# A change to a kernel

A Trainium2 kernel in Tile for eight cores. Each change is traced through the code before it is run; then its result is given, and at the end why.

## The inputs

From the reference program:

~~~python
kernel_name = 'mk_adj_preln_d1_adj_128_a03a24'
_drawn_inputs = setup_float32
def setup_float32(seed: int = 0):
    np.random.seed(seed)
    _w = jnp.asarray
    def _rec_inputs():
        import jax
        import jax.numpy as jnp
        _gk = jax.random.key(0)
        x = -0.000929 + 1 * jax.random.normal(jax.random.fold_in(_gk, 1), (8192, 128), jnp.float32)
        _a = jax.random.bernoulli(jax.random.fold_in(_gk, 2), 0.000976562, (8192, 8192))
        _a = jnp.logical_or(_a, jnp.eye(8192, dtype=bool))
        _af = _a.astype(jnp.float32)
        _af = _af * jax.random.uniform(jax.random.fold_in(_gk, 3), (8192, 8192), jnp.float32, 0.05, 1e+09)
        adj = _af
        return x, adj
    x, adj = _rec_inputs()
    def _L0_gnn_setup():
        import jax, jax.numpy as jnp
        import numpy as np
        N, F_IN, F_OUT, H = (8192, 128, 128, 4)
        NEG = -1000000000.0
        key = jax.random.key(0)
        k1, k2, k3, k4, k5 = jax.random.split(key, 5)
        x = jax.random.normal(k1, (N, F_IN), dtype=jnp.float32)
        edge = jax.random.uniform(k2, (N, N)) < 0.05
        mask = jnp.where(edge, 0.0, NEG).astype(jnp.float32)
        def xavier(k, shape, fan_in, fan_out):
            lim = float(np.sqrt(6.0 / (fan_in + fan_out)))
            return jax.random.uniform(k, shape, minval=-lim, maxval=lim, dtype=jnp.float32)
        W = xavier(k3, (H, F_IN, F_OUT), F_IN, F_OUT)
        a_src = xavier(k4, (H, F_OUT), F_OUT, 1)
        a_tgt = xavier(k5, (H, F_OUT), F_OUT, 1)
        return {'x': x, 'mask': mask, 'W': W, 'a_src': a_src, 'a_tgt': a_tgt}
    _L0_gnn_all = _L0_gnn_setup()
    _L0_gnn_in = {k: v for k, v in _L0_gnn_all.items() if k in ('W', 'a_src', 'a_tgt', )}
    del _L0_gnn_all
    return {
        "x": x,
        "adj": adj,
        "L0_gnn_W": _L0_gnn_in["W"],
        "L0_gnn_a_src": _L0_gnn_in["a_src"],
        "L0_gnn_a_tgt": _L0_gnn_in["a_tgt"],
    }
def setup_float32(seed=0):
    import zlib
    import numpy as np
    out = dict(_drawn_inputs(seed))
    spreads = {}
    factors = {}
    for name, (base, spread) in spreads.items():
        noise = np.random.default_rng([zlib.crc32(name.encode()), seed]).standard_normal(out[name].shape)
        drawn = base * np.exp(spread * noise) if base else spread * noise
        out[name] = jnp.asarray(drawn.astype(out[name].dtype))
    for name, factor in factors.items():
        out[name] = (out[name] * factor).astype(out[name].dtype)
    return out
def setup_inputs():
    return {k: jnp.asarray(v).astype(jnp.bfloat16) for k, v in setup_float32(0).items()}
~~~

## The kernel

This version passes the check below.

~~~python
from contextlib import ExitStack
from concourse import mybir, masks
import concourse.bass as bass
from concourse.kernels.custom_comms.mesh import tile_mesh_allgather_device
dt = mybir.dt
AF = mybir.ActivationFunctionType
ALU = mybir.AluOpType
AX = mybir.AxisListType
GROUPS = [list(range(8))]
NC = 8
RT = 8
H = 4
BW = 112
SW = 64
def input_shard_spec():
    rows = ("core_a", "core_b", "hbm")
    return {"x": (rows, None), "adj": (rows, None)}
SIZES = ((8,) * 8, (16,) * 4, (16,) * 4, (16, 16, 16, 8, 4, 2, 2))
LAG = 6
NMAX = 16
def is_v(h, j):
    return (j * 3) % 10 >= 3
def kernel(tc, ins, outs):
    nc = tc.nc
    f32, bf, f16 = dt.float32, dt.bfloat16, dt.float16
    x, adj = ins["x"], ins["adj"]
    Wd, asd, atd = ins["L0_gnn_W"], ins["L0_gnn_a_src"], ins["L0_gnn_a_tgt"]
    out = outs[0]
    with (
        tc.sbuf_pool(name="const", bufs=1) as cp,
        tc.sbuf_pool(name="work", bufs=2) as wp,
        tc.psum_pool(name="xps", bufs=3) as xp,
        tc.psum_pool(name="accps", bufs=1) as accp,
        ExitStack() as stack,
    ):
        prostack = ExitStack()
        pr = prostack.enter_context(tc.sbuf_pool(name="pro", bufs=1))
        xj = pr.tile([128, RT, 128], bf, name="xj")
        xo = cp.tile([128, RT, 128], bf, name="xo")
        wsb = cp.tile([128, H, 128], bf, name="wsb")
        abc = pr.tile([128, 2 * H, 128], bf, name="abc")
        nc.sync.dma_start(out=xj[:], in_=x[:, :].rearrange("(b p) f -> p b f", p=128))
        nc.scalar.dma_start(out=wsb[:], in_=Wd[:, :, :].rearrange("h f o -> f h o"))
        nc.scalar.dma_start(out=abc[:, 0:H, :], in_=asd[:, :].unsqueeze(0).to_broadcast([128, H, 128]))
        nc.scalar.dma_start(out=abc[:, H:2 * H, :], in_=atd[:, :].unsqueeze(0).to_broadcast([128, H, 128]))
        nc.sync.dma_start(out=xo[:], in_=x[:, :].rearrange("(p b) f -> p b f", p=128))
        adjt = [cp.tile([128, 10, 1024], bf, name=f"adj{k}") for k in range(2)]
        def load_adj(g):
            t = adjt[g % 2]
            c = g % NC
            cols = slice(c * 1024, c * 1024 + 1024)
            for hf in range(2):
                r0 = hf * 512
                nc.sync.dma_start(
                    out=t[0:BW, hf * 5:hf * 5 + 4, :],
                    in_=adj[r0:r0 + 448, cols].rearrange("(b p) j -> p b j", p=BW),
                )
                nc.sync.dma_start(out=t[0:SW, hf * 5 + 4, :], in_=adj[r0 + 448:r0 + 512, cols])
            return t
        idf = pr.tile([128, 128], f32, name="idf")
        idb = cp.tile([128, 128], bf, name="idb")
        idh = cp.tile([128, 128], f16, name="idh")
        ones = pr.tile([128, 128], f32, name="ones")
        masks.make_identity(nc, idf[:])
        nc.vector.tensor_copy(out=idb[:], in_=idf[:])
        nc.vector.tensor_copy(out=idh[:], in_=idf[:])
        nc.vector.memset(ones[:], 1.0)
        onesb = pr.tile([1, 1024], bf, name="onesb")
        nc.vector.memset(onesb[:], 1.0)
        for k in range(2):
            nc.scalar.dma_start(out=adjt[k][BW:BW + 1, :, :], in_=onesb[:].unsqueeze(1).to_broadcast([1, 10, 1024]))
            for q in (4, 9):
                nc.scalar.dma_start(out=adjt[k][SW:SW + 1, q, :], in_=onesb[:])
        aug = cp.tile([128, H, 2, 512], bf, name="aug")
        nc.gpsimd.memset(aug[:], 0.0)
        nc.gpsimd.tensor_copy(
            out=aug[0:BW, :, :, 0:448].rearrange("p h s (b k) -> p (h s) b k", b=4),
            in_=idb[0:BW, 0:BW].unsqueeze(1).unsqueeze(1).to_broadcast([BW, 2 * H, 4, BW]),
        )
        nc.gpsimd.tensor_copy(
            out=aug[0:SW, :, :, 448:512].rearrange("p h s k -> p (h s) k"),
            in_=idb[0:SW, 0:SW].unsqueeze(1).to_broadcast([SW, 2 * H, SW]),
        )
        hpay = cp.tile([128, 1024], bf, name="hpay")
        stpay = cp.tile([128, 64], f32, name="stpay")
        pay0 = hpay[:]
        bst = pr.tile([128, RT, 6], f32, name="bst")
        mv = pr.tile([128, RT, 2], f32, name="mv")
        rstd = pr.tile([128, RT], f32, name="rstd")
        hn = pr.tile([128, RT, 128], bf, name="hn")
        for b in range(RT):
            nc.vector.bn_stats(out=bst[:, b, :], in_=xj[:, b, :])
        for b in range(RT):
            nc.vector.bn_aggr(out=mv[:, b, :], in_=bst[:, b, :])
        nc.vector.tensor_scalar(out=rstd[:], in0=mv[:, :, 1], scalar1=1e-5, scalar2=None, op0=ALU.add)
        nc.scalar.activation(rstd[:], rstd[:], AF.Sqrt)
        nc.vector.reciprocal(out=rstd[:], in_=rstd[:])
        warm = pr.tile([128, 1], f32, name="warm")
        nc.scalar.activation(warm[:], rstd[:, 0:1], AF.Exp, scale=0.0)
        for b in range(RT):
            nc.vector.tensor_scalar(out=hn[:, b, :], in0=xj[:, b, :], scalar1=mv[:, b, 0:1], scalar2=rstd[:, b:b + 1], op0=ALU.subtract, op1=ALU.mult)
        nc.vector.tensor_scalar(out=pay0, in0=hn[:].rearrange("p b f -> p (b f)"), scalar1=0.0, scalar2=None, op0=ALU.max)
        prod = pr.tile([128, H, 128], f32, name="prod")
        wst = pr.tile([128, 2 * H], f32, name="wst")
        wstb = pr.tile([128, 2 * H], bf, name="wstb")
        for k in range(2):
            nc.vector.tensor_tensor(out=prod[:], in0=wsb[:], in1=abc[:, k * H:(k + 1) * H, :], op=ALU.mult)
            nc.vector.tensor_reduce(out=wst[:, k * H:(k + 1) * H], in_=prod[:], op=ALU.add, axis=AX.X)
        nc.vector.tensor_copy(out=wstb[:], in_=wst[:])
        wrep = cp.tile([128, H, 128], bf, name="wrep")
        nc.vector.tensor_copy(out=wrep[:], in_=wst[:, 0:H].unsqueeze(2).to_broadcast([128, H, 128]))
        hT = cp.tile([128, 1024], bf, name="hT")
        hTp = xp.tile([128, 1024], bf, name="X")
        for b in range(RT):
            nc.tensor.transpose(hTp[:, b * 128:b * 128 + 128], pay0[:, b * 128:b * 128 + 128], idb[:])
        nc.vector.tensor_copy(out=hT[:], in_=hTp[:])
        stp = xp.tile([128, RT, 2 * H], f32, name="X")
        for b in range(RT):
            nc.tensor.matmul(stp[:, b, :], hT[:, b * 128:b * 128 + 128], wstb[:], start=(b == 0), stop=True, skip_group_check=True)
        nc.vector.tensor_copy(out=stpay[:], in_=stp[:].rearrange("p b k -> p (b k)"))
        all0 = cp.tile([128, NC, 1024], bf, name="all0")
        allst = cp.tile([128, NC, 64], f32, name="allst")
        tile_mesh_allgather_device(tc, allst[:], stpay[:], "R p f -> S p R f", replica_groups=GROUPS, stream="st")
        tile_mesh_allgather_device(tc, all0[:], hpay[:], "R p f -> S p R f", replica_groups=GROUPS, stream="h")
        s08 = cp.tile([128, H, 1024], f16, name="s08")
        smx = cp.tile([128, H], f32, name="smx")
        def score_row(h):
            sp = xp.tile([128, 1024], f32, name="X")
            for hf in range(2):
                nc.tensor.matmul(sp[:, hf * 512:hf * 512 + 512], wrep[:, h, :], hT[:, hf * 512:hf * 512 + 512])
            srow = wp.tile([1, 2, 512], bf, name="srow")
            nc.vector.tensor_scalar(out=srow[0:1, :, :].rearrange("p s k -> p (s k)"), in0=sp[0:1, :], scalar1=0.2, scalar2=None, op0=ALU.mult)
            nc.scalar.activation(s08[:, h, :], sp[:], AF.Copy, scale=0.8)
            nc.vector.tensor_reduce(out=smx[:, h:h + 1], in_=sp[:], op=ALU.max, axis=AX.X)
            nc.sync.dma_start(out=aug[BW:BW + 1, h, :, 0:448], in_=srow[:, :, 0:448])
            nc.sync.dma_start(out=aug[SW:SW + 1, h, :, 448:512], in_=srow[:, :, 448:512])
        score_row(0)
        NJ = NC * RT
        nthr = cp.tile([128, H, NJ], f32, name="nthr")
        base = cp.tile([128, H, NJ], f32, name="base")
        def thresholds(c0, c1, h):
            n = (c1 - c0) * RT
            js = slice(c0 * RT, c1 * RT)
            tcol = allst[:, c0:c1, :].rearrange("p r (b k) -> p r b k", k=2 * H)[:, :, :, H + h]
            zt = wp.tile([128, NC, RT], f32, name="zt", bufs=1)
            z = zt[:, c0:c1, :]
            nv = nthr[:, h, js].rearrange("p (r b) -> p r b", b=RT)
            bv = base[:, h, js].rearrange("p (r b) -> p r b", b=RT)
            nc.vector.tensor_scalar(out=nv, in0=tcol, scalar1=-0.8, scalar2=None, op0=ALU.mult)
            nc.vector.tensor_scalar(out=z, in0=tcol, scalar1=smx[:, h:h + 1], scalar2=None, op0=ALU.add)
            nc.vector.scalar_tensor_tensor(out=z, in0=z, scalar=0.2, in1=z, op0=ALU.mult, op1=ALU.max)
            nc.vector.tensor_tensor(out=bv, in0=tcol, in1=z, op=ALU.subtract)
        thresholds(0, 1, 0)
        prostack.close()
        wtp = stack.enter_context(tc.sbuf_pool(name="wts", bufs=34, reuse_waits="tile"))
        amax = cp.tile([128, NJ], f32, name="amax")
        racc = cp.tile([128, 1024], f32, name="racc")
        def col_max(g, t):
            c = g % NC
            t1 = wp.tile([128, 4, 1024], bf, name="t1", bufs=1)
            nc.vector.tensor_tensor(out=t1[0:BW], in0=t[0:BW, 0:4, :], in1=t[0:BW, 5:9, :], op=ALU.max)
            nc.vector.tensor_tensor(out=t1[0:BW, 0:2, :], in0=t1[0:BW, 0:2, :], in1=t1[0:BW, 2:4, :], op=ALU.max)
            nc.vector.tensor_tensor(out=t1[0:BW, 0, :], in0=t1[0:BW, 0, :], in1=t1[0:BW, 1, :], op=ALU.max)
            for k in (4, 9):
                nc.vector.tensor_tensor(out=t1[0:SW, 0, :], in0=t1[0:SW, 0, :], in1=t[0:SW, k, :], op=ALU.max)
            tp = xp.tile([128, RT, BW], bf, name="X")
            for b in range(RT):
                nc.tensor.transpose(tp[:, b, :], t1[0:BW, 0, b * 128:b * 128 + 128], idb[0:BW, 0:BW])
            js = slice(c * RT, c * RT + RT)
            nc.vector.tensor_reduce(out=amax[:, js], in_=tp[:], op=ALU.max, axis=AX.X)
        def open_group(h, j0, n):
            js = slice(j0, j0 + n)
            bias = wp.tile([128, NMAX], f32, name="bias")
            pay = wp.tile([128, 2, n], f32, name="pay")
            nc.vector.tensor_tensor(out=bias[:, 0:n], in0=base[:, h, js], in1=amax[:, js], op=ALU.subtract)
            nc.vector.tensor_tensor(out=pay[:, 0, :], in0=amax[:, js], in1=base[:, h, js], op=ALU.subtract)
            return bias, pay
        def tile_y(h, j):
            y = wp.tile([128, 1024], f16, name="y", bufs=3)
            nc.vector.tensor_scalar(out=y[:], in0=s08[:, h, :], scalar1=nthr[:, h, j:j + 1], scalar2=None, op0=ALU.max)
            return y
        def tile_w(h, j, t, q, bias, pay, y):
            jt = j % RT
            w = wtp.tile([128, 1024], bf, name="w")
            X = xp.tile([128, 1024], f32, name="X")
            if y is not None:
                for hf in range(2):
                    nc.tensor.matmul(X[:, hf * 512:hf * 512 + 512], idh[:], y[:, hf * 512:hf * 512 + 512], start=True, stop=True, skip_group_check=True)
            for hf in range(2):
                for b in range(5):
                    k, n = (BW + 1, BW) if b < 4 else (SW + 1, SW)
                    o = hf * 512 + b * BW
                    nc.tensor.matmul(
                        X[:, o:o + n], t[0:k, hf * 5 + b, jt * 128:jt * 128 + 128], aug[0:k, h, hf, b * BW:b * BW + n],
                        start=(y is None and b == 0), stop=True, skip_group_check=True,
                    )
            src = X
            if y is None:
                src = wp.tile([128, 1024], f32, name="xv", bufs=2)
                nc.vector.scalar_tensor_tensor(out=src[:], in0=s08[:, h, :], scalar=nthr[:, h, j:j + 1], in1=X[:], op0=ALU.max, op1=ALU.add)
            nc.scalar.activation(w[:], src[:], AF.Exp, bias=bias[:, q:q + 1], accum_out=pay[:, 1, q:q + 1])
            return w
        def send(n, pay):
            ev = wp.tile([128, NC, 2, n], f32, name="ev")
            tile_mesh_allgather_device(
                tc, ev[:].rearrange("p r k q -> p r (k q)"), pay[:].rearrange("p k a -> p (k a)"),
                "R p f -> S p R f", replica_groups=GROUPS, stream="l",
            )
            return ev
        def receive(j0, n, pay, ev):
            mx = wp.tile([128, NMAX], f32, name="mx")
            d = wp.tile([128, NC + 1, NMAX], f32, name="d")
            el = wp.tile([128, NC, NMAX], f32, name="el")
            lg = wp.tile([128, NMAX], f32, name="lg")
            cc = wp.tile([128, NMAX], f32, name="cc")
            hc = wp.tile([128, NMAX, 128], bf, name="hc")
            nc.vector.tensor_reduce(out=mx[:, 0:n], in_=ev[:, :, 0, :].rearrange("p r q -> p q r"), op=ALU.max, axis=AX.X)
            nc.vector.tensor_tensor(out=d[:, 0:NC, 0:n], in0=ev[:, :, 0, :], in1=mx[:, 0:n].unsqueeze(1).to_broadcast([128, NC, n]), op=ALU.subtract)
            nc.vector.tensor_tensor(out=d[:, NC, 0:n], in0=pay[:, 0, :], in1=mx[:, 0:n], op=ALU.subtract)
            nc.scalar.activation(d[:, :, 0:n], d[:, :, 0:n], AF.Exp)
            nc.vector.tensor_tensor(out=el[:, :, 0:n], in0=d[:, 0:NC, 0:n], in1=ev[:, :, 1, :], op=ALU.mult)
            nc.vector.tensor_reduce(out=lg[:, 0:n], in_=el[:, :, 0:n].rearrange("p r q -> p q r"), op=ALU.add, axis=AX.X)
            nc.vector.reciprocal(out=lg[:, 0:n], in_=lg[:, 0:n])
            nc.vector.tensor_tensor(out=cc[:, 0:n], in0=lg[:, 0:n], in1=d[:, NC, 0:n], op=ALU.mult)
            for q in range(n):
                c, jt = divmod(j0 + q, RT)
                eng = nc.gpsimd if n > 4 else nc.vector
                eng.tensor_scalar(
                    out=hc[:, q, :], in0=all0[:, c, jt * 128:jt * 128 + 128],
                    scalar1=cc[:, q:q + 1], scalar2=1.0, op0=ALU.mult, op1=ALU.mult,
                )
            return hc
        acc = {}
        def main(h, j, hcq, w):
            if h not in acc:
                acc[h] = accp.tile([128, 1024], f32, name="acc")
            for hf in range(2):
                nc.tensor.matmul(
                    acc[h][:, hf * 512:hf * 512 + 512], hcq, w[:, hf * 512:hf * 512 + 512],
                    start=(j == 0), stop=(j == NJ - 1),
                )
        def finish(h):
            z = wp.tile([128, 1024], bf, name="z", bufs=1)
            nc.vector.tensor_copy(out=z[:], in_=acc[h][:])
            v = xp.tile([128, RT, 128], f32, name="X")
            for b in range(RT):
                zb = z[:].rearrange("f (p b) -> f b p", b=RT)
                hb = hT[:].rearrange("f (p b) -> f b p", b=RT)
                nc.tensor.matmul(v[:, b, :], zb[:, b, :], wsb[:, h, :], start=(b % 4 == 0), stop=True, skip_group_check=True)
                nc.tensor.matmul(v[:, b, :], hb[:, b, :], idb[:], start=False, stop=True, skip_group_check=True)
            vf = v[:].rearrange("p b o -> p (b o)")
            mn = wp.tile([128, 1024], f32, name="mn", bufs=1)
            nc.vector.tensor_scalar(out=mn[:], in0=vf, scalar1=0.0, scalar2=None, op0=ALU.min)
            nc.scalar.activation(mn[:], mn[:], AF.Exp)
            if h == 0:
                nc.vector.scalar_tensor_tensor(out=racc[:], in0=vf, scalar=0.0, in1=mn[:], op0=ALU.max, op1=ALU.add)
            else:
                nc.vector.scalar_tensor_tensor(out=mn[:], in0=vf, scalar=0.0, in1=mn[:], op0=ALU.max, op1=ALU.add)
                nc.vector.tensor_tensor(out=racc[:], in0=racc[:], in1=mn[:], op=ALU.add)
        groups = []
        for h in range(H):
            j0 = 0
            for n in SIZES[h]:
                groups.append((h, j0, n))
                j0 += n
        order = [(h, j) for h in range(H) for j in range(NJ)]
        at = {0: load_adj(0), 1: load_adj(1)}
        col_max(0, at[0])
        todo = []
        pend = None
        ys = {}
        def want_y(k):
            if k < len(order) and not is_v(*order[k]):
                ys[k] = tile_y(*order[k])
        for k in range(2):
            want_y(k)
        k = 0
        for gi, (h, j0, n) in enumerate(groups):
            bias, pay = open_group(h, j0, n)
            ws = []
            for q in range(n):
                j = j0 + q
                g = h * NC + j // RT
                lag = min(LAG, n - 1)
                if pend is not None and q == lag:
                    ph, pj, pn, ppay, pev, pws = pend
                    hc = receive(pj, pn, ppay, pev)
                    todo += [(ph, pj + i, hc[:, i, :], pws[i]) for i in range(pn)]
                    pend = None
                want_y(k + 2)
                ws.append(tile_w(h, j, at[g], q, bias, pay, ys.pop(k, None)))
                for _ in range(-(-len(todo) // (n - q)) if q >= lag else 0):
                    main(*todo.pop(0))
                if j % RT == RT - 1 and g + 2 < H * NC:
                    at[g + 2] = load_adj(g + 2)
                if j % RT == 3 and h == 0 and g + 1 < NC:
                    if g == 0:
                        thresholds(1, NC, 0)
                    col_max(g + 1, at[g + 1])
                if h + 1 < H and j == 40:
                    score_row(h + 1)
                    thresholds(0, NC, h + 1)
                k += 1
            if h > 0 and j0 == 0:
                finish(h - 1)
            pend = (h, j0, n, pay, send(n, pay), ws)
        ph, pj, pn, ppay, pev, pws = pend
        hc = receive(pj, pn, ppay, pev)
        for i in range(pn):
            main(ph, pj + i, hc[:, i, :], pws[i])
        finish(H - 1)
        stack.close()
        fp = stack.enter_context(tc.sbuf_pool(name="finp", bufs=1, reuse_waits="tile"))
        res = cp.tile([128, 1024], bf, name="res")
        nc.vector.tensor_scalar(out=racc[:], in0=racc[:], scalar1=0.25, scalar2=-1.0, op0=ALU.mult, op1=ALU.add)
        nc.vector.tensor_tensor(out=res[:], in0=racc[:], in1=xo[:].rearrange("p b f -> p (b f)"), op=ALU.add)
        fin = fp.tile([128, NC, 1024], bf, name="fin")
        tile_mesh_allgather_device(tc, fin[:], res[:], "R p f -> S p R f", replica_groups=GROUPS)
        nc.sync.dma_start(out=out[:, :].rearrange("(r p b) f -> p r (b f)", r=NC, p=128), in_=fin[:])
~~~

## The check

Each version is built for the chip and then run in the instruction-level simulator with its race detector on. The run must end, and the outputs must be finite and agree with the reference within bounds. A version can fail by a data race, a semaphore race, a deadlock, NaN or inf, wrong values, a read of memory that it has not written, or a refusal by the build. The simulator fills memory that was never written with NaN and refuses most reads of bytes that still belong to an earlier tile. Tile gives a tile its slot at its first write; tiles of one tag take their slots in the order in which the code first writes them, while other ready work may be reordered; a deadlock over slots is found when the kernel is built.

## Change 1, to the kernel above

~~~diff
--- before.py
+++ after.py
@@ -15,11 +15,14 @@
 def input_shard_spec():
     rows = ("core_a", "core_b", "hbm")
     return {"x": (rows, None), "adj": (rows, None)}
-SIZES = ((8,) * 8, (16,) * 4, (16,) * 4, (16, 16, 16, 8, 4, 2, 2))
-LAG = 6
+SIZES = ((8,) * 8, (16,) * 4, (16,) * 4, (16, 16, 16, 8, 4, 4))
+SEND = 3
+RECV = 8
 NMAX = 16
-def is_v(h, j):
-    return (j * 3) % 10 >= 3
+BIG = 6.0e4
+KINDS = ("PQVQPQVQVQPQVQQV", "VPVVVQVPVVVVVPVV")
+def kind(h, j):
+    return KINDS[min(h, 1)][j % 16]
 def kernel(tc, ins, outs):
     nc = tc.nc
     f32, bf, f16 = dt.float32, dt.bfloat16, dt.float16
@@ -122,16 +125,17 @@
         allst = cp.tile([128, NC, 64], f32, name="allst")
         tile_mesh_allgather_device(tc, allst[:], stpay[:], "R p f -> S p R f", replica_groups=GROUPS, stream="st")
         tile_mesh_allgather_device(tc, all0[:], hpay[:], "R p f -> S p R f", replica_groups=GROUPS, stream="h")
-        s08 = cp.tile([128, H, 1024], f16, name="s08")
+        s08 = {}
         smx = cp.tile([128, H], f32, name="smx")
         def score_row(h):
             sp = xp.tile([128, 1024], f32, name="X")
             for hf in range(2):
                 nc.tensor.matmul(sp[:, hf * 512:hf * 512 + 512], wrep[:, h, :], hT[:, hf * 512:hf * 512 + 512])
+            s08[h] = wp.tile([128, 1024], f16, name="s08")
             srow = wp.tile([1, 2, 512], bf, name="srow")
-            nc.vector.tensor_scalar(out=srow[0:1, :, :].rearrange("p s k -> p (s k)"), in0=sp[0:1, :], scalar1=0.2, scalar2=None, op0=ALU.mult)
-            nc.scalar.activation(s08[:, h, :], sp[:], AF.Copy, scale=0.8)
+            nc.scalar.activation(srow[0:1, :, :].rearrange("p s k -> p (s k)"), sp[0:1, :], AF.Copy, scale=0.2)
             nc.vector.tensor_reduce(out=smx[:, h:h + 1], in_=sp[:], op=ALU.max, axis=AX.X)
+            nc.vector.tensor_scalar(out=s08[h][:], in0=sp[:], scalar1=0.8, scalar2=BIG, op0=ALU.mult, op1=ALU.min)
             nc.sync.dma_start(out=aug[BW:BW + 1, h, :, 0:448], in_=srow[:, :, 0:448])
             nc.sync.dma_start(out=aug[SW:SW + 1, h, :, 448:512], in_=srow[:, :, 448:512])
         score_row(0)
@@ -146,28 +150,35 @@
             z = zt[:, c0:c1, :]
             nv = nthr[:, h, js].rearrange("p (r b) -> p r b", b=RT)
             bv = base[:, h, js].rearrange("p (r b) -> p r b", b=RT)
-            nc.vector.tensor_scalar(out=nv, in0=tcol, scalar1=-0.8, scalar2=None, op0=ALU.mult)
+            nc.vector.tensor_scalar(out=nv, in0=tcol, scalar1=-0.8, scalar2=BIG, op0=ALU.mult, op1=ALU.min)
+            nc.vector.tensor_scalar(out=nv, in0=nv, scalar1=-BIG, scalar2=None, op0=ALU.max)
             nc.vector.tensor_scalar(out=z, in0=tcol, scalar1=smx[:, h:h + 1], scalar2=None, op0=ALU.add)
             nc.vector.scalar_tensor_tensor(out=z, in0=z, scalar=0.2, in1=z, op0=ALU.mult, op1=ALU.max)
             nc.vector.tensor_tensor(out=bv, in0=tcol, in1=z, op=ALU.subtract)
         thresholds(0, 1, 0)
         prostack.close()
-        wtp = stack.enter_context(tc.sbuf_pool(name="wts", bufs=34, reuse_waits="tile"))
+        wtp = stack.enter_context(tc.sbuf_pool(name="wts", bufs=29, reuse_waits="tile"))
         amax = cp.tile([128, NJ], f32, name="amax")
         racc = cp.tile([128, 1024], f32, name="racc")
         def col_max(g, t):
             c = g % NC
             t1 = wp.tile([128, 4, 1024], bf, name="t1", bufs=1)
-            nc.vector.tensor_tensor(out=t1[0:BW], in0=t[0:BW, 0:4, :], in1=t[0:BW, 5:9, :], op=ALU.max)
-            nc.vector.tensor_tensor(out=t1[0:BW, 0:2, :], in0=t1[0:BW, 0:2, :], in1=t1[0:BW, 2:4, :], op=ALU.max)
-            nc.vector.tensor_tensor(out=t1[0:BW, 0, :], in0=t1[0:BW, 0, :], in1=t1[0:BW, 1, :], op=ALU.max)
-            for k in (4, 9):
-                nc.vector.tensor_tensor(out=t1[0:SW, 0, :], in0=t1[0:SW, 0, :], in1=t[0:SW, k, :], op=ALU.max)
-            tp = xp.tile([128, RT, BW], bf, name="X")
-            for b in range(RT):
-                nc.tensor.transpose(tp[:, b, :], t1[0:BW, 0, b * 128:b * 128 + 128], idb[0:BW, 0:BW])
+            def fold(o, i0, i1):
+                return lambda: nc.vector.tensor_tensor(out=o, in0=i0, in1=i1, op=ALU.max)
+            yield fold(t1[0:BW, 0:2, :], t[0:BW, 0:2, :], t[0:BW, 2:4, :])
+            yield fold(t1[0:BW, 2:4, :], t[0:BW, 5:7, :], t[0:BW, 7:9, :])
+            yield fold(t1[0:BW, 0:2, :], t1[0:BW, 0:2, :], t1[0:BW, 2:4, :])
+            yield fold(t1[0:BW, 0, :], t1[0:BW, 0, :], t1[0:BW, 1, :])
+            yield fold(t1[0:SW, 0, :], t1[0:SW, 0, :], t[0:SW, 4, :])
+            yield fold(t1[0:SW, 0, :], t1[0:SW, 0, :], t[0:SW, 9, :])
+            tp = []
+            def flip():
+                tp.append(xp.tile([128, RT, BW], bf, name="X"))
+                for b in range(RT):
+                    nc.tensor.transpose(tp[0][:, b, :], t1[0:BW, 0, b * 128:b * 128 + 128], idb[0:BW, 0:BW])
+            yield flip
             js = slice(c * RT, c * RT + RT)
-            nc.vector.tensor_reduce(out=amax[:, js], in_=tp[:], op=ALU.max, axis=AX.X)
+            yield lambda: nc.vector.tensor_reduce(out=amax[:, js], in_=tp[0][:], op=ALU.max, axis=AX.X)
         def open_group(h, j0, n):
             js = slice(j0, j0 + n)
             bias = wp.tile([128, NMAX], f32, name="bias")
@@ -176,12 +187,12 @@
             nc.vector.tensor_tensor(out=pay[:, 0, :], in0=amax[:, js], in1=base[:, h, js], op=ALU.subtract)
             return bias, pay
         def tile_y(h, j):
-            y = wp.tile([128, 1024], f16, name="y", bufs=3)
-            nc.vector.tensor_scalar(out=y[:], in0=s08[:, h, :], scalar1=nthr[:, h, j:j + 1], scalar2=None, op0=ALU.max)
+            y = wp.tile([128, 1024], f16, name="y", bufs=6)
+            eng = nc.vector if kind(h, j) == "Q" else nc.gpsimd
+            eng.tensor_scalar(out=y[:], in0=s08[h][:], scalar1=nthr[:, h, j:j + 1], scalar2=None, op0=ALU.max)
             return y
-        def tile_w(h, j, t, q, bias, pay, y):
+        def fill(h, j, t, y):
             jt = j % RT
-            w = wtp.tile([128, 1024], bf, name="w")
             X = xp.tile([128, 1024], f32, name="X")
             if y is not None:
                 for hf in range(2):
@@ -194,10 +205,14 @@
                         X[:, o:o + n], t[0:k, hf * 5 + b, jt * 128:jt * 128 + 128], aug[0:k, h, hf, b * BW:b * BW + n],
                         start=(y is None and b == 0), stop=True, skip_group_check=True,
                     )
+            return X
+        def weigh(h, j, X, y, bias, pay, q):
+            kd = kind(h, j)
+            w = wtp.tile([128, 1024], bf, name="w")
             src = X
-            if y is None:
-                src = wp.tile([128, 1024], f32, name="xv", bufs=2)
-                nc.vector.scalar_tensor_tensor(out=src[:], in0=s08[:, h, :], scalar=nthr[:, h, j:j + 1], in1=X[:], op0=ALU.max, op1=ALU.add)
+            if kd == "V":
+                src = wp.tile([128, 1024], f32, name="xv", bufs=3)
+                nc.vector.scalar_tensor_tensor(out=src[:], in0=s08[h][:], scalar=nthr[:, h, j:j + 1], in1=X[:], op0=ALU.max, op1=ALU.add)
             nc.scalar.activation(w[:], src[:], AF.Exp, bias=bias[:, q:q + 1], accum_out=pay[:, 1, q:q + 1])
             return w
         def send(n, pay):
@@ -207,28 +222,29 @@
                 "R p f -> S p R f", replica_groups=GROUPS, stream="l",
             )
             return ev
-        def receive(j0, n, pay, ev):
+        def receive(n, pay, ev):
             mx = wp.tile([128, NMAX], f32, name="mx")
             d = wp.tile([128, NC + 1, NMAX], f32, name="d")
             el = wp.tile([128, NC, NMAX], f32, name="el")
             lg = wp.tile([128, NMAX], f32, name="lg")
             cc = wp.tile([128, NMAX], f32, name="cc")
-            hc = wp.tile([128, NMAX, 128], bf, name="hc")
             nc.vector.tensor_reduce(out=mx[:, 0:n], in_=ev[:, :, 0, :].rearrange("p r q -> p q r"), op=ALU.max, axis=AX.X)
             nc.vector.tensor_tensor(out=d[:, 0:NC, 0:n], in0=ev[:, :, 0, :], in1=mx[:, 0:n].unsqueeze(1).to_broadcast([128, NC, n]), op=ALU.subtract)
             nc.vector.tensor_tensor(out=d[:, NC, 0:n], in0=pay[:, 0, :], in1=mx[:, 0:n], op=ALU.subtract)
             nc.scalar.activation(d[:, :, 0:n], d[:, :, 0:n], AF.Exp)
-            nc.vector.tensor_tensor(out=el[:, :, 0:n], in0=d[:, 0:NC, 0:n], in1=ev[:, :, 1, :], op=ALU.mult)
-            nc.vector.tensor_reduce(out=lg[:, 0:n], in_=el[:, :, 0:n].rearrange("p r q -> p q r"), op=ALU.add, axis=AX.X)
-            nc.vector.reciprocal(out=lg[:, 0:n], in_=lg[:, 0:n])
-            nc.vector.tensor_tensor(out=cc[:, 0:n], in0=lg[:, 0:n], in1=d[:, NC, 0:n], op=ALU.mult)
-            for q in range(n):
-                c, jt = divmod(j0 + q, RT)
-                eng = nc.gpsimd if n > 4 else nc.vector
-                eng.tensor_scalar(
-                    out=hc[:, q, :], in0=all0[:, c, jt * 128:jt * 128 + 128],
-                    scalar1=cc[:, q:q + 1], scalar2=1.0, op0=ALU.mult, op1=ALU.mult,
-                )
+            def rest():
+                nc.vector.tensor_tensor(out=el[:, :, 0:n], in0=d[:, 0:NC, 0:n], in1=ev[:, :, 1, :], op=ALU.mult)
+                nc.vector.tensor_reduce(out=lg[:, 0:n], in_=el[:, :, 0:n].rearrange("p r q -> p q r"), op=ALU.add, axis=AX.X)
+                nc.vector.reciprocal(out=lg[:, 0:n], in_=lg[:, 0:n])
+                nc.vector.tensor_tensor(out=cc[:, 0:n], in0=lg[:, 0:n], in1=d[:, NC, 0:n], op=ALU.mult)
+            return cc, rest
+        def scale(eng, j, cc, q):
+            c, jt = divmod(j, RT)
+            hc = wp.tile([128, 128], bf, name="hc", bufs=8)
+            eng.tensor_scalar(
+                out=hc[:], in0=all0[:, c, jt * 128:jt * 128 + 128],
+                scalar1=cc[:, q:q + 1], scalar2=1.0, op0=ALU.mult, op1=ALU.mult,
+            )
             return hc
         acc = {}
         def main(h, j, hcq, w):
@@ -236,7 +252,7 @@
                 acc[h] = accp.tile([128, 1024], f32, name="acc")
             for hf in range(2):
                 nc.tensor.matmul(
-                    acc[h][:, hf * 512:hf * 512 + 512], hcq, w[:, hf * 512:hf * 512 + 512],
+                    acc[h][:, hf * 512:hf * 512 + 512], hcq[:], w[:, hf * 512:hf * 512 + 512],
                     start=(j == 0), stop=(j == NJ - 1),
                 )
         def finish(h):
@@ -265,50 +281,79 @@
                 j0 += n
         order = [(h, j) for h in range(H) for j in range(NJ)]
         at = {0: load_adj(0), 1: load_adj(1)}
-        col_max(0, at[0])
-        todo = []
-        pend = None
+        for op in col_max(0, at[0]):
+            op()
+        thresholds(1, NC, 0)
         ys = {}
         def want_y(k):
-            if k < len(order) and not is_v(*order[k]):
+            if k < len(order) and kind(*order[k]) != "V":
                 ys[k] = tile_y(*order[k])
-        for k in range(2):
-            want_y(k)
-        k = 0
+        gof, first = {}, {}
         for gi, (h, j0, n) in enumerate(groups):
-            bias, pay = open_group(h, j0, n)
-            ws = []
+            first[len(gof)] = gi
             for q in range(n):
-                j = j0 + q
+                gof[len(gof)] = (gi, q)
+        events = {}
+        def when(k, f):
+            events.setdefault(k, []).append(f)
+        opened, todo, bg = {}, [], []
+        K = len(order)
+        def end_group(gi, k):
+            h, j0, n = groups[gi]
+            bias, pay, ws = opened[gi]
+            got = {}
+            def do_send():
+                got["ev"] = send(n, pay)
+            def do_receive():
+                got["cc"], got["rest"] = receive(n, pay, got["ev"])
+            def do_rest():
+                got["rest"]()
+                todo.extend((h, j0 + i, got["cc"], i, ws[i]) for i in range(n))
+            last = gi == len(groups) - 1
+            when(k + (0 if last else SEND), do_send)
+            when(k + (0 if last else RECV), do_receive)
+            when(k + (0 if last else RECV + 2), do_rest)
+        def drain(n, eng):
+            for _ in range(min(n, len(todo))):
+                h, j, cc, q, w = todo.pop(0)
+                main(h, j, scale(eng, j, cc, q), w)
+                if j == NJ - 1:
+                    if h < H - 1:
+                        finish(h)
+        with tc.manual_schedule(engines={mybir.EngineType.PE, mybir.EngineType.DVE, mybir.EngineType.Activation}):
+            for k in range(5):
+                want_y(k)
+            for k, (h, j) in enumerate(order):
+                gi, q = gof[k]
                 g = h * NC + j // RT
-                lag = min(LAG, n - 1)
-                if pend is not None and q == lag:
-                    ph, pj, pn, ppay, pev, pws = pend
-                    hc = receive(pj, pn, ppay, pev)
-                    todo += [(ph, pj + i, hc[:, i, :], pws[i]) for i in range(pn)]
-                    pend = None
-                want_y(k + 2)
-                ws.append(tile_w(h, j, at[g], q, bias, pay, ys.pop(k, None)))
-                for _ in range(-(-len(todo) // (n - q)) if q >= lag else 0):
-                    main(*todo.pop(0))
+                if k in first:
+                    _, j0, n = groups[first[k]]
+                    opened[gi] = open_group(h, j0, n) + ([],)
+                bias, pay, ws = opened[gi]
+                if h == 0 and j % RT == 3 and g + 1 < NC:
+                    bg += list(col_max(g + 1, at[g + 1]))
+                if h + 1 < H and j == 40:
+                    bg.append(lambda h=h: score_row(h + 1))
+                    bg.append(lambda h=h: thresholds(0, NC, h + 1))
+                want_y(k + 5)
+                for _ in range(2):
+                    if bg:
+                        bg.pop(0)()
+                y = ys.pop(k, None)
+                X = fill(h, j, at[g], y if kind(h, j) != "V" else None)
+                ws.append(weigh(h, j, X, y, bias, pay, q))
+                if q == groups[gi][2] - 1:
+                    end_group(gi, k)
                 if j % RT == RT - 1 and g + 2 < H * NC:
                     at[g + 2] = load_adj(g + 2)
-                if j % RT == 3 and h == 0 and g + 1 < NC:
-                    if g == 0:
-                        thresholds(1, NC, 0)
-                    col_max(g + 1, at[g + 1])
-                if h + 1 < H and j == 40:
-                    score_row(h + 1)
-                    thresholds(0, NC, h + 1)
-                k += 1
-            if h > 0 and j0 == 0:
-                finish(h - 1)
-            pend = (h, j0, n, pay, send(n, pay), ws)
-        ph, pj, pn, ppay, pev, pws = pend
-        hc = receive(pj, pn, ppay, pev)
-        for i in range(pn):
-            main(ph, pj + i, hc[:, i, :], pws[i])
-        finish(H - 1)
+                for f in events.pop(k, []):
+                    f()
+                drain(1 if len(todo) <= 17 else 2, nc.gpsimd)
+            for kk in sorted(events):
+                for f in events[kk]:
+                    f()
+            drain(len(todo), nc.vector)
+            finish(H - 1)
         stack.close()
         fp = stack.enter_context(tc.sbuf_pool(name="finp", bufs=1, reuse_waits="tile"))
         res = cp.tile([128, 1024], bf, name="res")
~~~

### Trace

1. The diff, hunk by hunk.
- Constants: `SIZES[3]` becomes (16,16,16,8,4,4). `SEND = 3`, `RECV = 8`, `BIG` and `KINDS` arrive, and `LAG` and `is_v` go.
- `score_row`: `s08` becomes a `wp` tile per head (2 slots). `srow` moves to the scalar engine and `s08` to the vector engine with a `min`.
- `thresholds`: `nthr` is clamped to ±`BIG`.
- `wts`: 34 slots become 29.
- `col_max`: becomes a generator of eight thunks, with `t1` (1 slot) and an `X` tile made inside `flip`.
- `tile_y`: 6 slots, on the vector or gpsimd engine. `tile_w` splits into `fill` and `weigh`, and `xv` gets 3 slots.
- `receive`: splits into a first half and `rest`. `hc` becomes a per-tile `scale` with 8 slots.
- Main loop: `events`, `todo` and `bg`, all under `tc.manual_schedule` for PE, DVE and Activation.

2. New operands. `srow` reads `sp[0:1, :]` from PSUM on the scalar engine, which the Trainium skill allows, and writes SBUF. `s08[h]` takes one PSUM input on the vector engine. The gpsimd `tensor_scalar` calls read `s08`, `nthr`, `all0` and `cc`, all SBUF, so no PSUM reaches that engine. Closed.

3. `s08[h+1]`: is it written before `want_y(k + 5)` reaches the next head? `score_row` and `thresholds` enter `bg` at j=40. The last earlier `col_max` list (j=35) is emptied by j=38, two thunks a trip, so both run at j=40. `want_y` first asks for the next head at j=59. `score_row(2)` at k=104 reuses the slot of `s08[0]`, whose last reader was at k=63. Closed.

4. `col_max`: does `amax` arrive in time? The list starts at j=3 and its eight thunks run at j=3, 4, 5, 6. `open_group` for j=8 reads it afterwards. `list(...)` only builds thunks; `tp` is filled by `flip` before the reduce thunk reads `tp[0]`. The two folds of slots 0..3 and 5..8 cover the same blocks as before, and 4 and 9 follow. Closed.

5. `y`, 6 slots: at trip k the live ones lie in k..k+5, at most six. `fill(k-1)` consumed its `y` earlier in code. Closed.

6. `X`, 3 slots: a `flip` tile may straddle a trip. Its reduce stands in the next trip's `bg` pops, ahead of that trip's `fill`, and each `fill` has its reader in the same trip. No `X` write needs a later reader. Closed.

7. `wts`, 29 slots. For groups of 16, a group ending at k reaches `todo` at k+10, when 16 + 10 = 26 tiles live. One then leaves per trip while one enters. The next group enters `todo` at k+26, again at 26. For the last head, the third group (ends k=239) enters at k=249. At k=255 the live ones are j=38..63, 26. Closed.

8. `pay`, two slots (`wp` has `bufs=2`). Its first write is in `open_group`: `nc.vector.tensor_tensor(out=pay[:, 0, :], ...)`. Its last reader is in `receive`: `nc.vector.tensor_tensor(out=d[:, NC, 0:n], in0=pay[:, 0, :], ...)`. The question is whether a third group can open before the first has been received.
- First trips, groups of 8: group 0 is k=0..7, its receive at 7+8=15. Group 2 opens at k=16, after that. Closed.
- Middle, groups of 16: a group ending at k is received at k+8, and the next but one opens at k+17. Closed.
- Last head, k = 192 + j. The group of 16 j=32..47 ends at k=239 and is received at 247. The group of 8 is k=240..247, the first group of 4 is k=248..251, the second is k=252..255.
- The group of 8 has `when(250, do_send)`, `when(255, do_receive)`, `when(257, do_rest)`. The first group of 4 has send 254, receive 259, rest 261.
- The second group of 4 opens at k=252. The two `pay` slots then belong to the group of 8 (last reader at k=255) and the first group of 4 (last reader at 259, run after the loop). Neither is free.

9. Can something reorder that? Both the write at k=252 and the releasing read at k=255 are vector-engine instructions. The code names `mybir.EngineType.DVE` in `tc.manual_schedule`, so as the name and the layout of the loop indicate, that engine keeps the written order. The write at k=252 then waits for a slot that only a later instruction of its own queue releases. The Trainium skill states VectorE's queue is strict FIFO, so the read cannot pass the waiting write on the chip either. This is a cycle over one tag, on every schedule with that order kept.

10. `ev`, two slots, same tail. The group of 8 writes `ev` at k=250, the first group of 4 at 254, the last group at 255 (`0 if last`). The group of 8 keeps its `ev` until `rest` at 257 reads `ev[:, :, 1, :]`. At k=255 the last group's `receive` makes the vector engine read the third `ev`, whose allgather waits for that slot, while `rest` of the group of 8 comes later on the same engine. This is a second cycle of the same kind.

11. Order of `todo` at the tail. `do_rest` of the last group runs at 255, before that of j=48..55 (257) and j=56..59 (261). `main` would issue j=60..63 ahead of j=48..59, so `stop` at j=63 precedes the accumulating matmuls of twelve further tiles, without `skip_group_check`. The Trainium skill says `last_mm` has no effect on hardware, so the sum would hold; whether the group check objects is not printed. This stands behind step 8 in any case.

12. Clamps and f16: `BIG` = 6.0e4 is below the f16 maximum, and `s08`, `nthr` at this input are small. No NaN comes from there.

13. Weighing. The certain fault is the slot cycle on `pay` at k=252, backed by the `ev` cycle at k=255. Slot deadlocks are found when the kernel is built, before any simulated value or group-order question matters. The one uncertainty is whether manual scheduling keeps the vector engine's order strictly. The forecast is a deadlock at the build.

Verdict before the run: it deadlocks (chance of passing: 6 in 100).

### Result

The version deadlocked.

~~~text
concourse.bass_interp.DeadlockException: Deadlock detected!
Tile pay_5991 (needed by I-5993, InstTensorTensor from kernel.py::187) is waiting for a slot of tag 'pay' (without tag= or offset=, a tile's tag is its name) of pool 'work' (bufs=2); all of that tag's slots are held by pay_5722, pay_5898.
Tile X_6058 (needed by I-6059, InstMatmult from kernel.py::204) is waiting for a slot of tag 'X' (without tag= or offset=, a tile's tag is its name) of pool 'xps' (bufs=3); all of that tag's slots are held by X_5994, X_6013, X_6032.
Tile ev_6082 (needed by I-6084, InstRemoteDMABroadcastHostgenTriggerAnt from custom_comms/mesh.py::135) is waiting for a slot of tag 'ev' (without tag= or offset=, a tile's tag is its name) of pool 'work' (bufs=2); all of that tag's slots are held by ev_5960, ev_6047.
If the tiles on a line above must be live at the same time, raise bufs= for their tag or give some of them another tag.
Core 0, ins I-6007, InstTensorScalarPtr from kernel.py::215 deadlocked waiting for instruction I-5993, InstTensorTensor from kernel.py::187 to start in instruction I-6007
Core 0, ins I-6008, InstActivation from kernel.py::216 deadlocked waiting for instruction I-6007, InstTensorScalarPtr from kernel.py::215 to complete in instruction I-6008
Core 0, ins I-6027, InstActivation from kernel.py::216 deadlocked waiting for instruction I-6008, InstActivation from kernel.py::216 to start in instruction I-6027
Core 0, ins I-6045, InstTensorScalarPtr from kernel.py::215 deadlocked waiting for instruction I-6007, InstTensorScalarPtr from kernel.py::215 to start in instruction I-6045
Core 0, ins I-6046, InstActivation from kernel.py::216 deadlocked waiting for instruction I-6045, InstTensorScalarPtr from kernel.py::215 to complete in instruction I-6046
Core 0, ins I-6046, InstActivation from kernel.py::216 deadlocked waiting for instruction I-6027, InstActivation from kernel.py::216 to start in instruction I-6046
[cut]
~~~

## Trying a fix

Step 8 found it: pay_5991 is the group opened at k=252, with pay_5722 and pay_5898 still holding both slots. Step 10 covers ev_6082, and step 11 the tail order. The end also overfills `cc`. The repair supplies a third `pay`, ordered events and drains between them.

~~~diff
--- before.py
+++ after.py
@@ -183,5 +183,5 @@
             js = slice(j0, j0 + n)
             bias = wp.tile([128, NMAX], f32, name="bias")
-            pay = wp.tile([128, 2, n], f32, name="pay")
+            pay = wp.tile([128, 2, n], f32, name="pay", bufs=3)
             nc.vector.tensor_tensor(out=bias[:, 0:n], in0=base[:, h, js], in1=amax[:, js], op=ALU.subtract)
             nc.vector.tensor_tensor(out=pay[:, 0, :], in0=amax[:, js], in1=base[:, h, js], op=ALU.subtract)
@@ -310,8 +310,7 @@
                 got["rest"]()
                 todo.extend((h, j0 + i, got["cc"], i, ws[i]) for i in range(n))
-            last = gi == len(groups) - 1
-            when(k + (0 if last else SEND), do_send)
-            when(k + (0 if last else RECV), do_receive)
-            when(k + (0 if last else RECV + 2), do_rest)
+            when(k + SEND, do_send)
+            when(k + RECV, do_receive)
+            when(k + RECV + 2, do_rest)
         def drain(n, eng):
             for _ in range(min(n, len(todo))):
@@ -353,5 +352,5 @@
                 for f in events[kk]:
                     f()
-            drain(len(todo), nc.vector)
+                drain(len(todo), nc.vector)
             finish(H - 1)
         stack.close()
~~~

Three `pay` slots carry the groups of 8, 4 and 4. The last `ev` is now sent at event 258, after `rest` at 257 frees the oldest. Each drain empties `todo`, so two `cc` slots suffice and j=63 comes last. `wts` still peaks at 26 of 29. The extra slot costs 128 bytes per partition. A fault further on that the deadlock hid, in values or a race, is the remaining risk. Chance of passing: 82 in 100.

The patched version passed the check.

The pass confirms that the three hunks together clear the build's deadlock; the patched version was not run on a chip. The patch cures the fault and keeps the change's design. It gives up the early last send, now 258 instead of 255, and queues draining on the vector engine ahead of later receives. No hunk ran alone, so the `cc` and order faults are not proven. Receiving the group of 8 before k=252 would also break the `pay` cycle; if its `rest` stayed at 257, the `ev` cycle would still need its own repair.

## Why change 1 failed

The deciding rule is that a tile waits while all of its tag's slots are held; the message prints it. Which reads release the slots, and their order, come from the code. In the old loop `q == lag` received a group inside the next one, so two slots of `pay` sufficed.

The X_6058 line follows from the same stall: three X tiles, likely those of k = 252 to 254, await stalled readers.

On a chip. The build stops while the instructions are being ordered, so no program exists and nothing reaches a chip.

The trace in hindsight. Step 8 decided it, with step 9 closing the cycle. The result settles step 9's doubt: I-6007 is held until I-5993 starts.

Step 6 is false in "a `flip` tile may straddle a trip". The eight thunks leave two a trip from an empty `bg`, so `flip` (seventh) and its reduce (eighth) leave in the same trip, such as j = 6; its closure stands.

Step 10's `ev` fault follows from the code, and the message prints that wait, though the stall at 252 alone would also hold the slot. The patched version keeps two `ev` slots and sends the last group at 258, after the rest at 257. Step 11's order is gone there too: the last rest is at 265, after 257 and 261. What the order alone would do is not run.

The trace missed `cc`: in the failing version its third live tile would meet two slots at 257. In the patched version the drain after each trailing event keeps two slots enough.

To carry over. When a change defers a tile's last reader by a fixed number of trips under a manual engine order, count the live tiles of each tag against its slots wherever groups are short, as at this tail, where several groups open before the first is received.
